# A change to a kernel

A Trainium2 kernel in raw Bass. Each change is traced through the code before it is run; then its result is given, and at the end why.

## The inputs

The reference program's inputs, by name, type and shape:

~~~text
x: float32 [4, 512, 128]
ctx_1024: float32 [4, 32, 128]
mask_Bx1xSxS2_ik1: int32 [4, 1, 512, 32]
g_xattn: float32 [4]
g_ffn: float32 [4]
L0_xattn_Wq: float32 [128, 128]
L0_xattn_bq: float32 [128]
L0_xattn_Wk: float32 [128, 128]
L0_xattn_bk: float32 [128]
L0_xattn_Wv: float32 [128, 128]
L0_xattn_bv: float32 [128]
L0_xattn_Wo: float32 [128, 128]
L0_xattn_bo: float32 [128]
L0_ffn_ln_scale: float32 [128]
L0_ffn_ln_bias: float32 [128]
L0_ffn_gate_w: float32 [8, 128]
L0_ffn_Wg: float32 [8, 128, 256]
L0_ffn_Wu: float32 [8, 128, 256]
L0_ffn_Wd: float32 [8, 256, 128]
L0_ffn_sWg: float32 [128, 256]
L0_ffn_sWu: float32 [128, 256]
L0_ffn_sWd: float32 [256, 128]
L1_xattn_ln1_g: float32 [128]
L1_xattn_ln1_b: float32 [128]
L1_xattn_ln2_g: float32 [128]
L1_xattn_ln2_b: float32 [128]
L1_xattn_Wq: float32 [128, 128]
L1_xattn_Wk: float32 [128, 128]
L1_xattn_Wv: float32 [128, 128]
L1_xattn_Wfc: float32 [128, 128]
L1_ffn_router_w: float32 [128, 8]
L1_ffn_w1: float32 [8, 128, 512]
L1_ffn_w2: float32 [8, 512, 128]
L1_ffn_bias: float32 [1, 1, 128]
L2_xattn_Wv: float32 [8, 8]
L2_xattn_Wk: float32 [8, 8]
L2_xattn_Wq: float32 [8, 8]
L2_xattn_Wout: float32 [128, 128]
L2_xattn_bout: float32 [128]
L2_ffn_router_w: float32 [8, 128]
L2_ffn_expert_bias: float32 [8]
L2_ffn_w1: float32 [8, 256, 128]
L2_ffn_w3: float32 [8, 256, 128]
L2_ffn_w2: float32 [8, 128, 256]
L2_ffn_sw1: float32 [2, 256, 128]
L2_ffn_sw3: float32 [2, 256, 128]
L2_ffn_sw2: float32 [2, 128, 256]
L3_xattn_Wq: float32 [128, 128]
L3_xattn_bq: float32 [128]
L3_xattn_Wv: float32 [128, 128]
L3_xattn_bv: float32 [128]
L3_ffn_Wr: float32 [128, 8]
L3_ffn_W1: float32 [8, 128, 512]
L3_ffn_b1: float32 [8, 512]
L3_ffn_W2: float32 [8, 512, 128]
L3_ffn_b2: float32 [8, 128]
~~~

## The kernel

This version passes the check below. Parts that the changes do not touch are left out, as marked.

~~~python
import concourse.bass as bass
from concourse import mybir
from contextlib import ExitStack
F32 = mybir.dt.float32
BF16 = mybir.dt.bfloat16
I32 = mybir.dt.int32
U32 = mybir.dt.uint32
ALU = mybir.AluOpType
ACT = mybir.ActivationFunctionType
AX = mybir.AxisListType
P = 128
B, S, D, KEYS = 4, 512, 128, 32
TOK = B * S
# ... lines 14 to 20 left out
E = 8
EPS = 1e-5
LAYERS = 4
TOPK = [2, 2, 2, 1]
WIDE = 512
FC = [2, 4, 2, 4]
# ... lines 27 to 29 left out
ROW = P + 1
NOWHERE = 2 * TOK
TILES = [(k * TOK + E * (P - 1)) // P for k in TOPK]
TILES[1] = SEG * CAP // P
MAXT = max(TILES)
RING = 4
TURN = 2 * RING
def flamingo(nc, x_d, ctx_d, mask_d, cols_d, rows_d, attnw_d, small_d, w1_d, w2_d, b1_d, b2_d, out_d):
    ctx = ExitStack()
    with ctx:
        def sb(name, shape, dt=F32):
            return ctx.enter_context(nc.sbuf_tensor(name, shape, dt))
        def sem(name):
            return ctx.enter_context(nc.semaphore(name))
        x = sb("x", [P, NTILE, D])
        ctx_sb = sb("ctx_sb", [P, D])
        ctxn = sb("ctxn", [P, D])
# ... lines 47 to 53 left out
        blockw = sb("blockw", [P, 3, P])
        tg = sb("tg", [P, 8])
        brow = sb("brow", [P, P])
        w1 = [sb("w1_0", [P, E + 1, WIDE]), sb("w1_1", [P, E, WIDE]), sb("w1_2", [P, E + 2, WIDE])]
# ... lines 58 to 64 stand in the diff
        vblk = sb("vblk", [P, B, NC, VW])
        v3 = sb("v3", [KEYS, B, D])
        xn = sb("xn", [P, GT, D])
        xT = sb("xT", [P, S])
# ... lines 69 to 73 left out
        xn2 = sb("xn2", [P, GT, D])
# ... lines 75 to 87 left out
        topi = sb("topi", [P, GT, 8], U32)
# ... lines 89 to 95 left out
        pos = sb("pos", [P, NTILE, 2], U32)
# ... lines 97 to 106 left out
        valid = sb("valid", [P, MAXT])
# ... lines 108 to 111 left out
        pad_r = sb("pad_r", [1, E], I32)
        gat = sb("gat", [P, 2, S])
        hsh = sb("hsh", [P, 4, S])
        xg = sb("xg", [P, RING, ROW])
# ... lines 116 to 124 stand in the diff
        before = sb("before", [P, P], BF16)
        onesb = sb("onesb", [P, P], BF16)
        ones = sb("ones", [1, P])
        minus_half = sb("minus_half", [P, 2 * GT])
# ... lines 129 to 135 left out
        seg_at = sb("seg_at", [P, TILES[1]])
        zeros = sb("zeros", [P, ROW])
        bank = [ctx.enter_context(nc.psum_tensor(f"bank{i}", [P, 512], F32)) for i in range(8)]
        slots = nc.dram_tensor("slots", [E * REGION, ROW], F32, kind="Internal").ap()
        slots1 = nc.dram_tensor("slots1", [SEG * CAP, ROW], F32, kind="Internal").ap()
        result = nc.dram_tensor("result", [2 * TOK, D], F32, kind="Internal").ap()
        C = {n: cols[:, i:i + 1] for i, n in enumerate(
            ["bq0", "bk0", "ln1_g", "ln1_b", "ln2_g", "ln2_b", "ffn_g", "ffn_b", "bq3", "bv3"])}
        router = [cols[:, 10 + E * l:10 + E * (l + 1)] for l in range(LAYERS)]
        R = {n: i * P for i, n in enumerate(["bv0", "bo0", "bo2", "bv3", "ffn1"])}
# ... lines 146 to 151 left out
        SCALE = [HD ** -0.5, HD ** -0.5, D ** -0.5, 1.0]
# ... lines 153 to 159 left out
        ld_w = [sem(f"ld_w{l}") for l in range(LAYERS)]
# ... lines 161 to 164 left out
        names = [
            "c_stat", "c_root", "c_norm", "c_t", "c_T", "c_k", "c_kT", "c_v", "c_blk",
            "a_stat", "a_root", "r_stat", "r_root", "stat2", "root2", "p_self",
            "a_sc", "a_sc2", "a_xt", "a_xT", "a_q", "a_qT", "a_s", "a_sub", "a_exp", "a_pt", "a_pT", "a_pv", "a_o",
            "a_ot", "a_oT", "a_pr", "a_x", "x_done",
# ... lines 170 to 176 stand in the diff
        filled = [sem(f"filled{q}") for q in range(RING)]
        put = [sem(f"put{q}") for q in range(RING)]
        back = [sem(f"back{g}") for g in range(NG)]
# ... lines 180 to 186 stand in the diff
            return 16 * sum(len(range(q, TILES[i], n)) for i in range(l))
        def g_at(l, g):
            return l * NG + g
        def n_at(l, n):
            return l * NTILE + n
        PERIOD = [GT, GT, GT, 3]
        AT = [dict(context=-4, combine=-8, stats=-8, scale=-7, tokens=-6, queries=-5,
                   next_context=20, stats_r=9, scale_r=10, stats2=10, tokens_r=11, scale2=11, tokens_r2=12, logits=12, pick=13,
                   ranks=13, place=14, scatter=14),
              dict(combine=-8, stats=-8, scale=-7, stats2=-6, scale2=-5, tokens=-4, queries=-3,
                   next_context=20, stats_r=9, scale_r=10, tokens_r=11, logits=11, pick=12, ranks=12, place=13, scatter=13),
              dict(combine=-8, stats=-8, scale=-7, tokens=-6, queries=-5,
                   next_context=20, stats_r=9, scale_r=10, tokens_r=11, logits=11, pick=12, ranks=12, place=13, scatter=13),
              dict(combine=-8, stats=-8, scale=-7, tokens=-6, queries=-5,
                   stats_r=5, scale_r=6, tokens_r=7, logits=8, pick=8, ranks=9, place=9, scatter=10)]
# ... lines 202 to 207 left out
        def last_step(l):
            return max(AT[l]["place"], AT[l]["scatter"] + 3) + PERIOD[l] * (NG - 1)
        def walk(l, tile, pieces, part=None):
            for s in range(min(AT[l].values()), last_step(l) + 1):
# ... lines 212 to 216 left out
                if part is not None and FIRST_PART[l] <= s < FIRST_PART[l] + len(shared_parts(l)):
                    part(l, *shared_parts(l)[s - FIRST_PART[l]])
        def rest_of_parts(l, part, between=None):
# ... lines 220 to 222 left out
            if between is not None:
# ... lines 224 to 226 left out
        def numbers(engine, table, start, n, top):
            return nc.values_load_multi_w_load_instructions(
                table[0:1, bass.ds(start, n) if not isinstance(start, int) else slice(start, start + n)],
                engines=[engine], min_val=0, max_val=top,
                skip_runtime_bounds_check_because="the table's entries are clamped when it is made")[1]
        def steps(eng, tiles, step, engine=None):
            def experts_of(first, k, n):
                if engine is None:
                    return {}
                if engine[1] == 1:
                    return {k + i: (first + i) // RING if isinstance(first, int) else first + (k + i) // RING
                            for i in range(n)}
                return dict(zip(range(k, k + n), numbers(engine[0], tab_e, first, n, E - 1)))
            turns = (tiles - 1 - RING) // TURN
            e = experts_of(0, 0, RING)
            for s in range(RING):
                step(s, s, e)
            with eng.Fori(0, turns) as turn:
                first = turn * (TURN // RING) if engine is not None and engine[1] == 1 else turn * TURN + (RING - 2)
                e = experts_of(first, RING - 2, TURN + 2)
                for k in range(RING, RING + TURN):
                    step(turn * TURN + k, k, e, True)
            s = RING + turns * TURN
            e = experts_of(s - 2, s - 2, tiles - s + 2)
            for s in range(s, tiles + 2):
                step(s, s, e)
        block = ctx.enter_context(nc.Block())
        @block.sync
        def _(sp):
            x_rows = x_d.rearrange("(t p) d -> p t d", p=P)
            sp.dma_start(ctx_sb[:], ctx_d).then_inc(ld_ctx, 16)
            sp.dma_start(x[:, 0:GT], x_rows[:, 0:GT]).then_inc(ld_x, 16)
            sp.dma_start(cols[:], cols_d).then_inc(ld_small, 16)
            sp.dma_start(attnw[:, 0:4], attnw_d[:, 0:4]).then_inc(ld_small, 16)
            sp.dma_start(rows[:], rows_d.to_broadcast([P, 5 * P + 16])).then_inc(ld_small, 16)
            sp.dma_start(x[:, GT:], x_rows[:, GT:]).then_inc(ld_more_x, 16)
            sp.dma_start(mask_i, mask_d).then_inc(ld_mask, 16)
            sp.dma_start(attnw[:, 4:], attnw_d[:, 4:]).then_inc(ld_attn, 16)
            sp.dma_start(w1[0][:], w1_d[0]).then_inc(ld_w[0], 16)
            sp.dma_start(w2[0][:, 0:(E + 1) * 2], w2_d[0]).then_inc(ld_w[0], 16)
            sp.wait_ge(const, 1)
            sp.dma_start(slots1.rearrange("(t p) d -> p t d", p=P),
                         zeros[:].unsqueeze(1).to_broadcast([P, SEG * CAP // P, ROW])).then_inc(zero_done, 16)
            for h in range(HEADS):
                sp.dma_start(small[h * HD:(h + 1) * HD], small_d).then_inc(ld_heads, 16)
            for l in (1, 2):
                sp.dma_start(w1[l][:], w1_d[l]).then_inc(ld_w[l], 16)
                sp.dma_start(w2[l][:], w2_d[l]).then_inc(ld_w[l], 16)
            for l in range(LAYERS):
                src = slots1 if l == 1 else slots
                if l != 1:
                    npad = sum(1 for i in range(l + 1) if i != 1)
                    sp.wait_ge(Z["m_pad"], npad)
                    for r in numbers(mybir.EngineType.SP, pad_r, 0, E, E * REGION - P):
                        sp.dma_start(slots[bass.ds(r, P), :], zeros[:]).then_inc(padded, 16)
                    sp.wait_ge(padded, 16 * E * npad)
                else:
                    sp.wait_ge(zero_done, 16)
                sp.wait_ge(scat[l], 16 * TOPK[l] * NTILE)
                sp.wait_ge(Z["m_tab"], l + 1)
                base = tile_base(l)
                def load(s, k, q, r):
                    if k >= RING:
                        sp.wait_ge(Z["t_x"], s + (base - RING + 1))
                        sp.wait_ge(Z["t_id"], s + (base - RING + 1))
                    sp.dma_start(xg[:, q, :], src[bass.ds(r, P), :]).then_inc(filled[q], 16)
                def starts(first, n):
                    if l == 1:
                        return [(first + i) * P for i in range(n)]
                    return numbers(mybir.EngineType.SP, tab_r, first, n, E * REGION - P)
                n = TILES[l]
                turns = n // RING - 1
                for s, r in enumerate(starts(0, RING)):
                    load(s, s, s, r)
                with sp.Fori(0, turns) as turn:
                    for k, r in enumerate(starts(turn * RING + RING, RING)):
                        load(turn * RING + (RING + k), RING, k, r)
                s = RING * (turns + 1)
# ... lines 305 to 307 left out
                for q in range(RING):
                    sp.wait_ge(put[q], ring_base(l + 1, q))
                for g in range(NG):
                    for k in range(TOPK[l]):
                        r0 = k * TOK + g * S
                        sp.dma_start(pay[:, k, g * GT:(g + 1) * GT, 0:D],
                                     result[r0:r0 + S, :].rearrange("(t p) d -> p t d", p=P)).then_inc(back[g], 16)
                if l == 0:
# ... lines 316 to 322 stand in the diff
                sp.dma_start(out_d[g * S:(g + 1) * S, :].rearrange("(t p) d -> p t d", p=P),
                             x[:, g * GT:(g + 1) * GT]).then_inc(out_done, 16)
            sp.wait_ge(out_done, 16 * NG)
        @block.gpsimd
        def _(pool):
            pool.memset(zeros[:], 0.0).then_inc(const, 1)
            pool.memset(ident[:], 0.0)
# ... lines 330 to 345 left out
            pool.iota(pay[:, :, :, D], [[TOK, 2], [P, NTILE]], base=0, channel_multiplier=1, allow_small_or_imprecise_dtypes=True)
            pool.drain()
            pool.affine_select(out=ident[:], in_=ident[:], compare_op=ALU.not_equal, fill=1.0, base=0,
# ... lines 349 to 371 left out
            def roots(i, lo, hi, done):
                pool.tensor_scalar(shift[i][:, lo:hi], mv[i][:, lo:hi, 0], -1.0, None, ALU.mult)
                own(pool.tensor_scalar(rstd[i][:, lo:hi], mv[i][:, lo:hi, 1], EPS, None, ALU.add))
                own(pool.tensor_tensor(rstd[i][:, lo:hi], rstd[i][:, lo:hi], minus_half[:, lo:hi], ALU.pow))
                pool.tensor_tensor(shift[i][:, lo:hi], shift[i][:, lo:hi], rstd[i][:, lo:hi],
                                   ALU.mult).then_inc(done, 1)
# ... lines 378 to 392 left out
            def scatter_rows(k, half):
                def scatter(l, g):
                    if k >= TOPK[l]:
                        return
                    pool.wait_ge(Z["r_pos"], g_at(l, g) + 1)
                    if k == 1:
                        pool.wait_ge(Z["r_rows"], g_at(l, g) + 1)
                    if l == 1 and g == 0 and k == half == 0:
                        pool.wait_ge(zero_done, 16)
                    for t in range(g * GT + half * GT // 2, g * GT + (half + 1) * GT // 2):
                        pool.indirect_dma_start(
                            out=(slots1 if l == 1 else slots)[:, :],
                            out_offset=bass.IndirectOffsetOnAxis(ap=pos[:, t, k:k + 1], axis=0),
                            in_=pay[:, k, t, :], in_offset=None,
                            bounds_check=(SEG * CAP if l == 1 else E * REGION) - 1, oob_is_err=False).then_inc(scat[l], 16)
                return scatter
# ... lines 409 to 411 left out
            for l in range(LAYERS):
                at = AT[l]
                walk(l, lambda l, s: None, [
                    (at["stats"], GROUPS, root),
                    (at["context"] if l == 0 else 0, (0,) if l == 0 else (), context),
                    (at["stats_r"], GROUPS, root_routed),
                    *([(at["stats2"], GROUPS, root2)] if l < 2 else []),
# ... lines 419 to 437 stand in the diff
            def context(l, g=0):
                src = ctxTn if l == 1 else ctxT
                out = bank[5]
                if l == 0:
                    pe.wait_ge(ld_ctx, 16)
                    pe.transpose(out[:, 0:P], ctx_sb[:], ident[:])
                    pe.wait_ge(Z["c_norm"], 1)
                    pe.transpose(out[:, P:2 * P], ctxn[:], ident[:]).then_inc(Z["c_t"], 1)
# ... lines 446 to 468 left out
            def transpose_tokens(l, g):
# ... lines 470 to 473 left out
                for t in range(GT):
                    last = pe.transpose(bank[0][:, t * P:(t + 1) * P], xn[:, t, :], ident[:])
# ... lines 476 to 481 left out
            def tile(l, s):
                if l == 3:
                    return
                if 0 <= s - 1 < NTILE:
# ... lines 486 to 490 left out
                    for c in range(NC):
                        last = pe.transpose(bank[4][:, c * P:(c + 1) * P], pt[:, c, :], ident[:])
# ... lines 493 to 503 left out
                if 0 <= s - 4 < NTILE:
# ... lines 505 to 508 left out
                    pe.transpose(bank[5][:, 0:P], o[:, n % 2, :], ident[:]).then_inc(Z["a_ot"], 1)
# ... lines 510 to 561 left out
            def transpose_routed2(l, g):
                pe.wait_ge(Z["r_sc2"], g + 1)
                pe.wait_ge(Z["r_xT"], g_at(l, g) + 1)
                for t in range(GT):
                    last = pe.transpose(bank[1][:, t * P:(t + 1) * P], xn2[:, t, :], ident[:])
# ... lines 567 to 582 left out
            def ranks(l, g):
# ... lines 584 to 587 left out
                def add(out, w, counts, n, start=False, stop=False):
                    if l == 1:
                        return pe.matmul(out, w[:], counts.to_broadcast([P, n, 2, E]), start=start, stop=stop)
                    for k in range(TOPK[l]):
                        last = pe.matmul(out, w[:], counts[:, :, k:k + 1, :].to_broadcast([P, n, 2, E]),
                                         start=start and k == 0, stop=stop and k == TOPK[l] - 1)
                    return last
                pe.matmul(out, onesb[:], row_base[l == 1][:].unsqueeze(1).to_broadcast([P, GT, 2, E]), start=True, stop=False)
                for u in range(g):
                    add(out, onesb, gsum[:, u:u + 1], GT)
                for t in range(GT - 1):
                    add(out[:, t + 1:], onesb, picks[:, g, t:t + 1], GT - 1 - t)
                last = add(out, before, picks[:, g], GT, stop=True)
                if g == NG - 1:
                    total = bank[BANK_R[l][2]][:, GT * SEG:(GT + 1) * SEG].rearrange("p (t k e) -> p t k e", t=1, k=2)
                    for u in range(g):
                        add(total, onesb, gsum[:, u:u + 1], 1, start=u == 0)
                    for t in range(GT):
                        last = add(total, onesb, picks[:, g, t:t + 1], 1, stop=t == GT - 1)
                last.then_inc(Z["r_rank"], 1)
            def spread_tables(l):
                if l == 1:
                    return
                n = TILES[l]
# ... lines 612 to 614 left out
            def shared(l, g, i):
                n = 2 * (NG * grown(NSH, l) + NSH[l] * g) + i
                if i < 2 * NSH[l]:
                    j, c = i // 2, i % 2
                    if g == 0 and i == 0:
                        pe.wait_ge(ld_w[l], 32)
# ... lines 621 to 623 left out
                    pe.matmul(bank[2 + c][:], w1[l][:, E + j, c * P:(c + 1) * P], xfT[:, g * S:(g + 1) * S],
                              start=True, stop=True)
                    pe.matmul(bank[4 + c][:], w1[l][:, E + j, (2 + c) * P:(3 + c) * P], xfT[:, g * S:(g + 1) * S],
# ... lines 627 to 634 left out
                    for c in range(i):
                        last = pe.matmul(bank[6 + g % 2][:, t * P:(t + 1) * P], hsh[:, c, t * P:(t + 1) * P],
                                         w2[l][:, E * 2 + c, :], start=c == 0, stop=c == i - 1)
                last.then_inc(Z["s_y"], 1)
# ... lines 639 to 645 stand in the diff
                    pe.wait_ge(filled[q], (s + (RING - q)) * (16 // RING) + ring_base(l, q))
# ... lines 647 to 686 stand in the diff
            for l in range(LAYERS):
                three = GROUPS if l == 3 else ()
                at = AT[l]
                walk(l, tile, [
# ... lines 691 to 699 left out
                pe.wait_ge(ld_w[l], 16 * (4 if l == 3 else 2))
                rest_of_parts(l, shared, spread_tables)
                pe.wait_ge(Z["m_tab"], l + 1)
                experts(l)
        @block.scalar
        def _(act):
            def context(l, g=0):
                src = bank[5]
                if l == 0:
# ... lines 709 to 711 left out
                    act.copy(ctxT[:], src[:, 0:P])
                    act.activation(ctxTn[:], src[:, P:2 * P], ACT.Identity, bias=C["ln1_b"],
                                       scale=C["ln1_g"])
                    act.drain()
                    for i, keys in enumerate((ctxT, ctxTn)):
                        for b in range(B):
                            last = act.copy(ctxR[:, i, b], keys[:, b * KEYS:(b + 1) * KEYS].unsqueeze(1)
                                            .to_broadcast([P, HC, KEYS]))
                    last.then_inc(Z["c_T"], 1)
                act.wait_ge(Z["c_k"], l + 1)
                if l in (0, 3):
                    act.activation(kT[:], src[:, 0:P], ACT.Identity,
                                   bias=C["bk0" if l == 0 else "bv3"]).then_inc(Z["c_kT"], 1)
                else:
                    act.copy(kT[:], src[:, 0:P]).then_inc(Z["c_kT"], 1)
            def next_context(l, g):
                context(l + 1)
            def scale(dst, src, i, lo, done):
                for t in range(GT):
                    last = act.activation(dst(t), src(t), ACT.Identity, bias=shift[i][:, lo + t:lo + t + 1],
# ... lines 732 to 741 left out
            def scale_routed(l, g):
                act.wait_ge(Z["r_root"], g_at(l, g) + 1)
                scale(lambda t: pay[:, 0, g * GT + t, 0:D], lambda t: x[:, g * GT + t, :], 0, GT, Z["r_sc"])
            def scale_routed2(l, g):
# ... lines 746 to 748 left out
                scale(lambda t: xn2[:, t, :], lambda t: pay[:, 0, g * GT + t, 0:D], 1, GT, Z["r_sc2"])
            def copy_tokens(l, g):
# ... lines 751 to 753 left out
                if l == 1:
                    act.activation(xT[:], bank[0][:], ACT.Identity, bias=C["ln2_b"], scale=C["ln2_g"]).then_inc(Z["a_xT"], 1)
                else:
                    act.copy(xT[:], bank[0][:]).then_inc(Z["a_xT"], 1)
            def copy_queries(l, g):
                act.wait_ge(Z["a_q"], g_at(l, g) + 1)
                if l in (0, 3):
                    act.activation(qT[:, g % 2], bank[0][:], ACT.Identity,
                                   bias=C["bq0" if l == 0 else "bq3"]).then_inc(Z["a_qT"], 1)
                else:
                    act.copy(qT[:, g % 2], bank[0][:]).then_inc(Z["a_qT"], 1)
            def tile(l, s):
                if l == 3:
                    return
                if 0 <= s - 1 < NTILE:
# ... lines 769 to 772 left out
                    act.copy(probT[:, n % 2].rearrange("p c n -> p (c n)"), bank[4][:]).then_inc(Z["a_pT"], 1)
                if 0 <= s - 4 < NTILE:
# ... lines 775 to 778 left out
                    act.copy(oT[:, n % 2, :], bank[5][:, 0:P]).then_inc(Z["a_oT"], 1)
# ... lines 780 to 785 left out
            def copy3(l, g):
                act.wait_ge(Z["a_pt"], n_at(3, g) + 1)
                act.wait_ge(Z["a_pr"], n_at(3, g))
                act.copy(probT[0:KEYS, 0].rearrange("p t n -> p (t n)"), bank[4][0:KEYS, :]).then_inc(Z["a_pT"], 1)
            def copy_routed(l, g):
                act.wait_ge(Z["r_xt"], g_at(l, g) + 1)
                act.copy(xfT[:, g * S:(g + 1) * S], bank[1][:]).then_inc(Z["r_xT"], 1)
                if TOPK[l] == 2:
                    act.wait_ge(Z["r_sc"], g_at(l, g) + 1)
                    act.copy(pay[:, 1, g * GT:(g + 1) * GT, 0:D],
                             pay[:, 0, g * GT:(g + 1) * GT, 0:D]).then_inc(Z["r_rows"], 1)
            def copy_routed2(l, g):
# ... lines 798 to 800 left out
                act.activation(xnT[:], bank[1][:], ACT.Identity, bias=C["ffn_b"], scale=C["ffn_g"]).then_inc(Z["r_xT2"], 1)
# ... lines 802 to 804 left out
            def shared(l, g, i):
                if i < 2 * NSH[l]:
                    n, c = 2 * (NG * grown(NSH, l) + NSH[l] * g) + i, i % 2
                    act.wait_ge(Z["s_h"], n + 1)
                    if n >= 2:
                        act.wait_ge(Z["s_act"], n - 1)
# ... lines 811 to 854 stand in the diff
                walk(l, tile, [
                    (at["context"] if l == 0 else 0, (0,) if l == 0 else (), context),
                    (at["next_context"] if l < 3 else 0, (0,) if l < 3 else (), next_context),
# ... lines 858 to 862 left out
                    (at["scale_r"], GROUPS, scale_routed),
                    (at["tokens_r"], GROUPS, copy_routed),
                    *([(at["scale2"], GROUPS, scale_routed2),
                       (at["tokens_r2"], GROUPS, copy_routed2)] if l == 0 else [])], shared)
                exp_logits(l)
                rest_of_parts(l, shared)
                experts(l)
        @block.vector
        def _(dve):
            dve.wait_ge(const, 2)
            def statistics(i, src, lo, done):
                dve.drain()
# ... lines 875 to 890 left out
            def stats2(l, g):
                if g_at(l, g):
                    dve.wait_ge(Z["root2"], g_at(l, g))
                if l == 0:
                    dve.wait_ge(Z["r_sc"], g + 1)
                    statistics(1, lambda t: pay[:, 0, g * GT + t, 0:D], GT, Z["stat2"])
# ... lines 897 to 899 left out
            def prepare(l, g):
                dve.wait_ge(ld_mask, 16)
                dve.tensor_scalar(maskT[:], mask_i, 0.0, -1e20, ALU.is_equal, ALU.mult)
                dve.wait_ge(tg_done, 1)
                dve.tensor_scalar(brow[:], rows[:, R["ffn1"]:R["ffn1"] + P], tg[:, 5:6], None, ALU.mult)
            def context(l, g=0):
                if l == 0:
# ... lines 907 to 911 left out
                    dve.tensor_scalar(ctxn[:], ctx_sb[:], mv[0][:, GT, 0:1], rstd[0][:, GT:GT + 1], ALU.subtract,
                                      ALU.mult).then_inc(Z["c_norm"], 1)
                    dve.tensor_copy(vblk[:, :, :, HC * HD:VW].rearrange("p b c j -> p (b c) j"),
                                    chunkmask[:].unsqueeze(1).to_broadcast([P, B * NC, HC]))
                if l == 2:
                    dve.wait_ge(ld_heads, 16 * HEADS)
                    for i in range(3):
                        last = dve.tensor_tensor(blockw[:, i, :].rearrange("p (h e) -> p h e", h=HEADS),
                                                 small[:, i, :].unsqueeze(1).to_broadcast([P, HEADS, HD]),
                                                 headmask[:].unsqueeze(2).to_broadcast([P, HEADS, HD]), ALU.mult)
                    last.then_inc(blk_done, 1)
                if l < 3:
                    dve.wait_ge(Z["c_kT"], l + 1)
                    for b in range(B):
                        dve.tensor_tensor(kblk[:, b],
                                          kT[:, b * KEYS:(b + 1) * KEYS].unsqueeze(1).to_broadcast([P, HEADS, KEYS]),
                                          headmask[:].unsqueeze(2).to_broadcast([P, HEADS, KEYS]), ALU.mult)
                    dve.wait_ge(Z["c_v"], l + 1)
                    for b in range(B):
                        last = dve.tensor_tensor(
                            vblk[:, b, :, 0:HC * HD].rearrange("p c (j d) -> p c j d", j=HC),
                            bank[6][:, b * P:(b + 1) * P].rearrange("p (c j d) -> p c j d", c=NC, j=HC),
                            chunkmask[:].unsqueeze(1).unsqueeze(3).to_broadcast([P, NC, HC, HD]), ALU.mult)
# ... lines 935 to 941 left out
            def tile(l, s):
                if l == 3:
                    return
                if 0 <= s - 6 < NTILE:
                    dve.wait_ge(Z["a_pr"], n_at(l, s - 6) + 1)
                    dve.scalar_tensor_tensor(x[:, s - 6, :], bank[7][:, 0:P], tg[:, l:l + 1], x[:, s - 6, :],
                                             ALU.mult, ALU.add).then_inc(Z["a_x"], 1)
# ... lines 949 to 961 left out
                if norm:
                    if M >= 2:
                        dve.wait_ge(Z["a_ot"], M - 1)
                    dve.tensor_tensor(o[:, p, :].rearrange("p (c j d) -> p c j d", c=NC, j=HC),
                                      pv[:, :, 0:HC * HD].rearrange("p c (j d) -> p c j d", j=HC),
                                      rinv[:, p, :].rearrange("p (c j) -> p c j", c=NC).unsqueeze(3)
                                      .to_broadcast([P, NC, HC, HD]), ALU.mult).then_inc(Z["a_o"], 1)
# ... lines 969 to 981 left out
            def norm3(l, g):
# ... lines 983 to 987 left out
                dve.tensor_tensor(prob[:, 0, 0:GT, :], prob[:, 0, 0:GT, :],
                                  rinv[:, 1, 0:GT].unsqueeze(2).to_broadcast([P, GT, KEYS]),
                                  ALU.mult).then_inc(Z["a_o"], 1)
            def into_x3(l, g):
                dve.wait_ge(Z["a_pr"], n_at(3, g) + 1)
                xs = x[:, g * GT:(g + 1) * GT].rearrange("p t d -> p (t d)")
                dve.scalar_tensor_tensor(xs, bank[6][:], tg[:, 3:4], xs, ALU.mult, ALU.add).then_inc(Z["a_x"], 1)
# ... lines 995 to 1006 left out
            def place_rows(l, g):
# ... lines 1008 to 1016 left out
                with nc.allow_low_precision(reason="counts up to 4, and whole numbers below 2 ** 24"):
# ... lines 1018 to 1020 left out
                    dve.tensor_reduce(pos[:, g * GT:(g + 1) * GT, :], place[:], AX.X, ALU.add).then_inc(Z["r_pos"], 1)
            def weights(l):
# ... lines 1023 to 1046 left out
                dve.tensor_scalar(wts[:], wts[:], tg[:, 4 + l:5 + l], None, ALU.mult)
            def tables(l):
                dve.tensor_tensor(ex[:], top[:], top[:, :, 0:1].to_broadcast([P, NTILE, 8]),
                                  ALU.subtract).then_inc(Z["r_top"], 1)
                if l == 1:
                    dve.tensor_copy(count[:], bank[1][:, GT * SEG:(GT + 1) * SEG])
                    dve.drain()
                    n = TILES[1]
                    dve.tensor_tensor(valid[:, 0:n].rearrange("p (e k j) -> p e k j", e=E, k=2),
                                      count[:].rearrange("p (k e) -> p e k", k=2).unsqueeze(3).to_broadcast([P, E, 2, CAP // P]),
                                      seg_at[:].rearrange("p (e k j) -> p e k j", e=E, k=2), ALU.is_gt)
                    dve.drain()
                    dve.tensor_scalar(away[:, 0:n], valid[:, 0:n], -float(NOWHERE), float(NOWHERE), ALU.mult,
                                      ALU.add).then_inc(Z["m_tab"], 1)
                    dve.drain()
                    return
                n = TILES[l]
# ... lines 1064 to 1066 left out
                dve.tensor_tensor(pad_f[:], cnt, region0[:], ALU.add)
                dve.tensor_tensor(cmp1[:], cnt.unsqueeze(2).to_broadcast([P, E, NTILE]),
                                  slot128[:].unsqueeze(1).to_broadcast([P, E, NTILE]), ALU.is_gt)
                dve.drain()
                dve.tensor_copy(pad_r[:], pad_f[0:1, :]).then_inc(Z["m_pad"], 1)
                dve.tensor_reduce(ntil[:], cmp1[:], AX.X, ALU.add)
                dve.drain()
                dve.tensor_tensor(cmp2[:], upper[:], ntil[:].unsqueeze(1).to_broadcast([P, E, E]), ALU.mult)
                dve.drain()
                dve.tensor_reduce(cum[:], cmp2[:], AX.X, ALU.add)
# ... lines 1077 to 1081 left out
                dve.tensor_reduce(te[:], ge_in[:], AX.X, ALU.add)
                dve.tensor_tensor(tw[:], ge_in[:], ntil[:], ALU.mult)
                dve.drain()
                dve.tensor_reduce(tb[:], tw[:], AX.X, ALU.add)
# ... lines 1086 to 1089 left out
                dve.tensor_tensor(tw[:], ge_ex[:], cnt, ALU.mult)
                dve.drain()
                dve.tensor_scalar(tb[:], tb[:], float(NTILE - 1), None, ALU.min)
                dve.tensor_reduce(tn[:], tw[:], AX.X, ALU.add)
                dve.drain()
                dve.scalar_tensor_tensor(tb[:], tn[:], 0.0, tb[:], ALU.is_gt, ALU.mult)
                dve.drain()
                dve.scalar_tensor_tensor(start[:], te[:], float(REGION // P), tb[:], ALU.mult, ALU.add)
                dve.scalar_tensor_tensor(fill[:], tb[:], -float(P), tn[:], ALU.mult, ALU.add)
                dve.drain()
                dve.tensor_scalar(diagonals[:, 0, 0:n], ident[:, 0:n], te[:], None, ALU.mult)
                dve.tensor_scalar(diagonals[:, 1, 0:n], ident[:, 0:n], start[:], None, ALU.mult)
                dve.tensor_scalar(diagonals[:, 2, 0:n], ident[:, 0:n], fill[:], float(P), ALU.mult,
# ... lines 1103 to 1106 left out
                dve.tensor_scalar(tab_r[:, 0:n], spread[0:1, 1], float(P), None, ALU.mult)
                dve.tensor_scalar(valid[:, 0:n], spread[:, 2], part[:], None, ALU.is_gt).then_inc(Z["m_tab"], 1)
                dve.drain()
                dve.tensor_scalar(away[:, 0:n], valid[:, 0:n], -float(NOWHERE), float(NOWHERE), ALU.mult, ALU.add)
                dve.drain()
            def shared(l, g, i):
                m = (0 if l == 0 else NG) + g
                if i < 2 * NSH[l]:
# ... lines 1115 to 1118 left out
                    dve.tensor_tensor(hsh[:, i, :], gat[:, c, :], bank[4 + c][:], ALU.mult).then_inc(Z["s_act"], 1)
                    return
                dve.wait_ge(Z["s_y"], m + 1)
                xs = x[:, g * GT:(g + 1) * GT].rearrange("p t d -> p (t d)")
                dve.scalar_tensor_tensor(xs, bank[6 + g % 2][:], tg[:, 4 + l:5 + l], xs, ALU.mult,
                                         ALU.add).then_inc(Z["s_x"], 1)
# ... lines 1125 to 1178 stand in the diff
                for k in range(TOPK[l]):
                    for t in range(g * GT, (g + 1) * GT):
                        last = dve.scalar_tensor_tensor(x[:, t, :], pay[:, k, t, 0:D], wts[:, t, k:k + 1], x[:, t, :],
                                                        ALU.mult, ALU.add)
                    dve.drain()
                if l == 1:
                    xs = x[:, g * GT:(g + 1) * GT]
                    dve.tensor_tensor(xs, xs, brow[:].unsqueeze(1).to_broadcast([P, GT, D]), ALU.add)
# ... lines 1187 to 1191 left out
            for l in range(LAYERS):
# ... lines 1193 to 1205 left out
                if l == 3:
                    dve.wait_ge(ld_w[3], 16 * 4)
# ... lines 1208 to 1212 left out
def kernel(**inputs):
# ... lines 1214 to 1218 left out
    def columns(*names):
        return [a[n].reshape(P, 1) for n in names]
    def wide(*parts):
        return c(np.concatenate(parts, axis=2).transpose(1, 0, 2))
    def tall(w):
        e, f, d = w.shape
        return c(w.reshape(e, f // P, P, d).transpose(2, 0, 1, 3).reshape(P, e * (f // P), d))
    def stack(*ws):
        return np.concatenate([w if w.ndim == 3 else w[None] for w in ws], axis=0)
    cols = c(np.concatenate(columns("L0_xattn_bq", "L0_xattn_bk", "L1_xattn_ln1_g", "L1_xattn_ln1_b", "L1_xattn_ln2_g",
                                    "L1_xattn_ln2_b", "L0_ffn_ln_scale", "L0_ffn_ln_bias", "L3_xattn_bq", "L3_xattn_bv")
                            + [a["L0_ffn_gate_w"].T, a["L1_ffn_router_w"], a["L2_ffn_router_w"].T, a["L3_ffn_Wr"]], axis=1))
    rows = c(np.concatenate([a["L0_xattn_bv"], a["L0_xattn_bo"], a["L2_xattn_bout"], a["L3_xattn_bv"],
                             a["L1_ffn_bias"].reshape(-1), a["L2_ffn_expert_bias"], a["g_xattn"], a["g_ffn"]])[None])
    attnw = c(np.stack([a["L0_xattn_Wq"].T, a["L0_xattn_Wk"].T, a["L0_xattn_Wv"].T, a["L0_xattn_Wo"].T,
                        a["L1_xattn_Wq"], a["L1_xattn_Wk"], a["L1_xattn_Wv"], a["L1_xattn_Wfc"],
                        a["L2_xattn_Wout"].T, a["L3_xattn_Wq"], a["L3_xattn_Wv"]], axis=1))
    small = c(np.stack([a["L2_xattn_Wq"].T, a["L2_xattn_Wk"].T, a["L2_xattn_Wv"].T], axis=1))
    T = lambda w: w.transpose(0, 2, 1)
    w1 = [wide(stack(a["L0_ffn_Wg"], a["L0_ffn_sWg"]), stack(a["L0_ffn_Wu"], a["L0_ffn_sWu"])),
          wide(a["L1_ffn_w1"]),
          wide(stack(T(a["L2_ffn_w1"]), T(a["L2_ffn_sw1"])), stack(T(a["L2_ffn_w3"]), T(a["L2_ffn_sw3"]))),
          wide(a["L3_ffn_W1"])]
    w2 = [tall(stack(a["L0_ffn_Wd"], a["L0_ffn_sWd"])), tall(a["L1_ffn_w2"]),
          tall(stack(T(a["L2_ffn_w2"]), T(a["L2_ffn_sw2"]))), tall(a["L3_ffn_W2"])]
# ... lines 1244 to 1250 stand in the diff
    out = nc.dram_tensor("out_0", (TOK, D), F32, kind="ExternalOutput").ap()
    flamingo(nc, h["x"], h["ctx"], h["mask"], h["cols"], h["rows"], h["attnw"], h["small"],
             [h[f"w1_{l}"] for l in range(LAYERS)], [h[f"w2_{l}"] for l in range(LAYERS)], h["b1"], h["b2"], out)
    got = run_bass_kernel_spmd(nc, [{f"in_{n}": v for n, v in arrays.items()}], core_ids=[0])
    return got.results[0]["out_0"].reshape(B, S, D)
~~~

## The check

Each version is built for the chip and then run in the instruction-level simulator with its race detector on. The run must end, and the outputs must be finite and agree with the reference within bounds. A version can fail by a data race, a semaphore race, a deadlock, NaN or inf, wrong values, a read of memory that it has not written, or a refusal by the build. The simulator fills memory that was never written with NaN and refuses most reads of bytes that still belong to an earlier tile.

## Change 1, to the kernel above

~~~diff
--- before.py
+++ after.py
@@ -58,7 +58,7 @@
         w2 = [sb("w2_0", [P, E * 4, D]), sb("w2_1", [P, E * 4, D]), sb("w2_2", [P, (E + 2) * 2, D])]
         w1.append(w1[0])
         w2.append(w2[0])
-        b1 = w1[1][:].rearrange("p e n -> p (e n)")
+        b1 = sb("b1", [P, E * WIDE // P])
         b2 = w2[1][:, 0:E].rearrange("p c n -> p (c n)")
         kT = sb("kT", [P, P])
         kblk = sb("kblk", [P, B, HEADS, KEYS])
@@ -116,9 +116,9 @@
         xgT = xnT[:, 0:2 * P].rearrange("p (b n) -> p b n", b=2)
         hid = hsh[:, 0:2]
         pre = hsh[:, 2:4]
-        hidT = gat[:].rearrange("p b (c n) -> p b c n", c=4)
+        wide = gat[:]
         ysb = xn2
-        row = sb("row", [P, RING], U32)
+        row = sb("row", [P, TURN], U32)
         ident = sb("ident", [P, P])
         headmask = sb("headmask", [P, HEADS])
         chunkmask = sb("chunkmask", [P, HC])
@@ -170,7 +170,7 @@
             "r_sc", "r_rows", "r_sc2", "r_xt", "r_xT", "r_xt2", "r_xT2", "r_lg", "r_top", "r_ex", "r_pick", "r_rank", "r_pos",
             "m_pad", "m_diag", "m_row", "m_tab",
             "s_h", "s_gate", "s_act", "s_y", "s_x",
-            "t_x", "t_xT", "t_h", "t_pre", "t_hid", "t_ht", "t_hT", "t_y", "t_ysb", "t_id", "t_go"]
+            "t_x", "t_xT", "t_w", "t_h", "t_pre", "t_hid", "t_y", "t_ysb", "t_id", "t_go"]
         Z = {n: sem(n) for n in names}
         scat = [sem(f"scat{l}") for l in range(LAYERS)]
         padded = sem("padded")
@@ -180,7 +180,7 @@
         out_done = sem("out_done")
         def grown(per_layer, l):
             return sum(per_layer[:l])
-        PRE = [TILES[0], 0, TILES[2], TILES[3]]
+        PRE = [TILES[0], 0, TILES[2], 0]
         def tile_base(l, counts=TILES):
             return grown(counts, l)
         def ring_base(l, q, n=RING):
@@ -316,7 +316,7 @@
                     sp.dma_start(w1[3][:, 0:E], w1_d[3]).then_inc(ld_w[3], 16)
                     sp.dma_start(w2[3][:, 0:4 * E], w2_d[3]).then_inc(ld_w[3], 16)
                 if l == 1:
-                    sp.dma_start(b1, b1_d.to_broadcast([P, E * WIDE])).then_inc(ld_w[3], 16)
+                    sp.dma_start(b1[:], b1_d).then_inc(ld_w[3], 16)
                     sp.dma_start(b2, b2_d.to_broadcast([P, E * D])).then_inc(ld_w[3], 16)
             for g in range(NG):
                 sp.wait_ge(Z["x_done"], g + 1)
@@ -419,19 +419,20 @@
                     *[(at["scatter"] + 2 * k + half, GROUPS, scatter_rows(k, half))
                       for k in range(TOPK[l]) for half in range(2)]])
                 base = tile_base(l)
-                def scatter(s, q):
+                def scatter(s, i):
+                    q = i % RING
                     pool.wait_ge(Z["t_ysb"], s + (base + 1))
                     pool.wait_ge(Z["t_id"], s + (base + 1))
                     pool.sem_inc(Z["t_go"], 1)
                     pool.indirect_dma_start(
-                        out=result[:, :], out_offset=bass.IndirectOffsetOnAxis(ap=row[:, q:q + 1], axis=0),
+                        out=result[:, :], out_offset=bass.IndirectOffsetOnAxis(ap=row[:, i:i + 1], axis=0),
                         in_=ysb[:, q, :], in_offset=None,
                         bounds_check=2 * TOK - 1, oob_is_err=False).then_inc(put[q], 16)
-                with pool.Fori(0, TILES[l] // RING) as turn:
-                    for q in range(RING):
-                        scatter(turn * RING + q, q)
-                for s in range(TILES[l] // RING * RING, TILES[l]):
-                    scatter(s, s % RING)
+                with pool.Fori(0, TILES[l] // TURN) as turn:
+                    for i in range(TURN):
+                        scatter(turn * TURN + i, i)
+                for s in range(TILES[l] // TURN * TURN, TILES[l]):
+                    scatter(s, s % TURN)
         @block.tensor
         def _(pe):
             pe.wait_ge(const, 2)
@@ -639,7 +640,6 @@
             def experts(l):
                 base = tile_base(l)
                 nf = FC[l]
-                w1f = w1[l][:].rearrange("p e n -> p (e n)")
                 w2f = w2[l][:].rearrange("p c n -> p (c n)")
                 def transpose_x(s, k):
                     q = k % RING
@@ -647,40 +647,32 @@
                     if k >= 2:
                         pe.wait_ge(Z["t_xT"], s + (base - 1))
                     pe.transpose(bank[k % 2][:, 0:P], xg[:, q, 0:D], ident[:]).then_inc(Z["t_x"], 1)
-                def first(s, k, e):
+                def first(s, k):
+                    p = k % 2
                     pe.wait_ge(Z["t_xT"], s + (base + 1))
+                    pe.wait_ge(Z["t_w"], s + (base + 1))
                     if k >= 2:
-                        pe.wait_ge(Z["t_hid"] if l != 3 else Z["t_pre"],
-                                   s + (base - 1) if l != 3 else s + (tile_base(3, PRE) - 1))
-                    pe.matmul(bank[2 + k % 2][:], xgT[:, k % 2, :], w1f[:, bass.ds(e * WIDE, WIDE)],
-                              start=True, stop=True).then_inc(Z["t_h"], 1)
-                def transpose_h(s, k):
+                        pe.wait_ge(Z["t_hid"], s + (base - 1))
+                    for c in range(WIDE // P):
+                        last = pe.matmul(bank[2 + p][:, c * P:(c + 1) * P], wide[:, p, c * P:(c + 1) * P], xgT[:, p, :],
+                                         start=True, stop=True)
+                    last.then_inc(Z["t_h"], 1)
+                def second(s, k, e):
+                    pe.wait_ge(Z["t_hid"], s + (base + 1))
                     if l == 1 and k == 0:
                         pe.wait_ge(Z["c_blk"], l + 2)
-                    pe.wait_ge(Z["t_hid"], s + (base + 1))
-                    if k >= 2:
-                        pe.wait_ge(Z["t_hT"], s + (base - 1))
-                    for c in range(nf):
-                        last = pe.transpose(bank[4 + k % 2][:, c * P:(c + 1) * P], hid[:, k % 2, c * P:(c + 1) * P],
-                                            ident[:])
-                    last.then_inc(Z["t_ht"], 1)
-                def second(s, k, e):
-                    pe.wait_ge(Z["t_hT"], s + (base + 1))
                     if k >= 2:
                         pe.wait_ge(Z["t_ysb"], s + (base - 1))
                     for c in range(nf):
-                        last = pe.matmul(bank[6 + k % 2][:, 0:D], hidT[:, k % 2, c, :],
+                        last = pe.matmul(bank[6 + k % 2][:, 0:D], hid[:, k % 2, c * P:(c + 1) * P],
                                          w2f[:, bass.ds(e * (nf * D) + c * D, D)], start=c == 0, stop=c == nf - 1)
                     last.then_inc(Z["t_y"], 1)
                 n = TILES[l]
-                transpose_x(0, 0)
                 def step(s, k, e, full=False):
+                    if full or 0 <= k - 1 < n:
+                        first(s - 1, k - 1)
                     if full or k < n:
-                        first(s, k, e[k])
-                    if full or k + 1 < n:
-                        transpose_x(s + 1, k + 1)
-                    if full or 0 <= k - 1 < n:
-                        transpose_h(s - 1, k - 1)
+                        transpose_x(s, k)
                     if full or 0 <= k - 2 < n:
                         second(s - 2, k - 2, e[k - 2])
                 steps(pe, n, step, (mybir.EngineType.PE, l))
@@ -811,44 +803,36 @@
                     act.activation(gat[:, c, :], bank[2 + c][:], ACT.Silu).then_inc(Z["s_gate"], 1)
             def experts(l):
                 base = tile_base(l)
-                pbase = tile_base(l, PRE)
+                nf = FC[l]
                 def copy_x(s, k):
                     act.wait_ge(Z["t_x"], s + (base + 1))
                     if k >= 2:
                         act.wait_ge(Z["t_h"], s + (base - 1))
                     act.copy(xgT[:, k % 2, :], bank[k % 2][:, 0:P]).then_inc(Z["t_xT"], 1)
-                def function(s, k):
+                def function(s, k, e):
                     p = k % 2
+                    act.wait_ge(Z["t_h"], s + (base + 1))
                     if l in (0, 2):
-                        act.wait_ge(Z["t_h"], s + (base + 1))
                         if k >= 2:
                             act.wait_ge(Z["t_hid"], s + (base - 1))
                         act.activation(pre[:, p, 0:256], bank[2 + p][:, 0:256], ACT.Silu).then_inc(Z["t_pre"], 1)
                         return
                     if k >= 2:
-                        act.wait_ge(Z["t_ht"], s + (base - 1))
+                        act.wait_ge(Z["t_y"], s + (base - 1))
                     if l == 1:
-                        act.wait_ge(Z["t_h"], s + (base + 1))
                         act.activation(hid[:, p, :], bank[2 + p][:], ACT.Gelu_apprx_tanh).then_inc(Z["t_hid"], 1)
-                    else:
-                        act.wait_ge(Z["t_pre"], s + (pbase + 1))
-                        act.activation(hid[:, p, :], pre[:, p, :], ACT.Gelu).then_inc(Z["t_hid"], 1)
-                def copy_h(s, k):
-                    p = k % 2
-                    act.wait_ge(Z["t_ht"], s + (base + 1))
-                    if k >= 2:
-                        act.wait_ge(Z["t_y"], s + (base - 1))
-                    act.copy(hidT[:, p].rearrange("p c n -> p (c n)"), bank[4 + p][:]).then_inc(Z["t_hT"], 1)
+                        return
+                    for c in range(nf):
+                        last = act.activation(hid[:, p, c * P:(c + 1) * P], bank[2 + p][:, c * P:(c + 1) * P], ACT.Gelu,
+                                              bias=b1[:, bass.ds(e * nf + c, 1)])
+                    last.then_inc(Z["t_hid"], 1)
                 n = TILES[l]
-                copy_x(0, 0)
                 def step(s, k, e, full=False):
-                    if full or k + 1 < n:
-                        copy_x(s + 1, k + 1)
-                    if l == 3 and (full or 0 <= k - 1 < n):
-                        copy_h(s - 1, k - 1)
                     if full or k < n:
-                        function(s, k)
-                steps(act, n, step)
+                        copy_x(s, k)
+                    if full or 0 <= k - 1 < n:
+                        function(s - 1, k - 1, e.get(k - 1))
+                steps(act, n, step, (mybir.EngineType.Activation, l) if l == 3 else None)
             for l in range(LAYERS):
                 three = GROUPS if l == 3 else ()
                 at = AT[l]
@@ -1125,54 +1109,44 @@
             def experts(l):
                 base = tile_base(l)
                 pbase = tile_base(l, PRE)
-                nf = FC[l]
+                w1f = w1[l][:].rearrange("p e n -> p (e n)")
                 n = TILES[l]
                 def ids(s, k):
-                    q = k % RING
+                    q, i = k % RING, k % TURN
                     dve.wait_ge(filled[q], (s + (RING - q)) * (16 // RING) + ring_base(l, q))
-                    if k >= RING:
-                        dve.wait_ge(put[q], (s - q) * (16 // RING) + ring_base(l, q))
-                    dve.scalar_tensor_tensor(row[:, q:q + 1], xg[:, q, D:D + 1], valid[:, bass.ds(s, 1)],
+                    dve.scalar_tensor_tensor(row[:, i:i + 1], xg[:, q, D:D + 1], valid[:, bass.ds(s, 1)],
                                              away[:, bass.ds(s, 1)], ALU.mult, ALU.add).then_inc(Z["t_id"], 1)
+                def stage(s, k, e):
+                    if k >= 2:
+                        dve.wait_ge(Z["t_h"], s + (base - 1))
+                    dve.tensor_scalar(wide[:, k % 2, :], w1f[:, bass.ds(e * WIDE, WIDE)], 1.0, None,
+                                      ALU.mult).then_inc(Z["t_w"], 1)
                 def gate_up(s, k):
                     p = k % 2
                     dve.wait_ge(Z["t_pre"], s + (pbase + 1))
                     if k >= 2:
-                        dve.wait_ge(Z["t_ht"], s + (base - 1))
+                        dve.wait_ge(Z["t_y"], s + (base - 1))
                     dve.tensor_tensor(hid[:, p, 0:256], pre[:, p, 0:256], bank[2 + p][:, 256:512], ALU.mult).then_inc(Z["t_hid"], 1)
-                def bias(s, k, e):
-                    p = k % 2
-                    dve.wait_ge(Z["t_h"], s + (base + 1))
-                    if k >= 2:
-                        dve.wait_ge(Z["t_hid"], s + (base - 1))
-                    dve.tensor_tensor(pre[:, p, :], bank[2 + p][:], b1[:, bass.ds(e * WIDE, WIDE)], ALU.add).then_inc(Z["t_pre"], 1)
-                def copy_h(s, k):
-                    p = k % 2
-                    dve.wait_ge(Z["t_ht"], s + (base + 1))
-                    if k >= 2:
-                        dve.wait_ge(Z["t_y"], s + (base - 1))
-                    dve.tensor_copy(hidT[:, p, 0:nf].rearrange("p c n -> p (c n)"), bank[4 + p][:, 0:nf * P]).then_inc(Z["t_hT"], 1)
                 def copy_y(s, k, e):
                     p, q = k % 2, k % RING
                     dve.wait_ge(Z["t_y"], s + (base + 1))
+                    if k >= RING:
+                        dve.wait_ge(put[q], (s - q) * (16 // RING) + ring_base(l, q))
                     if l == 3:
                         dve.tensor_tensor(ysb[:, q, :], bank[6 + p][:, 0:D], b2[:, bass.ds(e * D, D)], ALU.add).then_inc(Z["t_ysb"], 1)
                     else:
                         dve.tensor_copy(ysb[:, q, :], bank[6 + p][:, 0:D]).then_inc(Z["t_ysb"], 1)
                 def step(s, k, e, full=False):
-                    if l == 3 and (full or k < n):
-                        bias(s, k, e[k])
-                    if l != 3 and (full or 0 <= k - 1 < n):
-                        copy_h(s - 1, k - 1)
-                    if l in (0, 2) and (full or k < n):
-                        gate_up(s, k)
                     if full or k < n:
+                        stage(s, k, e[k])
                         ids(s, k)
+                    if l in (0, 2) and (full or 0 <= k - 1 < n):
+                        gate_up(s - 1, k - 1)
                     if full or 0 <= k - 2 < n:
                         copy_y(s - 2, k - 2, e.get(k - 2))
                     if k == 0:
                         weights(l)
-                steps(dve, n, step, (mybir.EngineType.DVE, l) if l == 3 else None)
+                steps(dve, n, step, (mybir.EngineType.DVE, l))
             def combine(l, g):
                 dve.wait_ge(back[g], 16 * sum(TOPK[:l + 1]))
                 dve.drain()
@@ -1244,7 +1218,7 @@
     arrays = {"x": c(a["x"].reshape(TOK, D)), "ctx": c(a["ctx_1024"].reshape(B * KEYS, D)),
               "mask": c(a["mask_Bx1xSxS2_ik1"].reshape(TOK, KEYS).T), "cols": cols, "rows": rows, "attnw": attnw,
               "small": small, **{f"w1_{l}": w1[l] for l in range(LAYERS)}, **{f"w2_{l}": w2[l] for l in range(LAYERS)},
-              "b1": c(a["L3_ffn_b1"].reshape(1, -1)), "b2": c(a["L3_ffn_b2"].reshape(1, -1))}
+              "b1": c(a["L3_ffn_b1"].reshape(-1, P).T), "b2": c(a["L3_ffn_b2"].reshape(1, -1))}
     nc = bacc.Bacc("TRN2", target_bir_lowering=False, num_devices=1)
     h = {n: nc.dram_tensor(f"in_{n}", v.shape, mybir.dt.from_np(v.dtype), kind="ExternalInput").ap()
          for n, v in arrays.items()}
~~~

### Trace

1. Hunks, in order.
 - `b1` becomes its own `[P, 32]` tensor instead of a view of `w1[1]`.
 - `hidT` goes; `wide = gat[:]`; `row` grows from 4 to 8 columns.
 - Semaphores: `t_ht`, `t_hT` go, `t_w` comes. `PRE[3]` becomes 0.
 - SP loads `b1[:]` directly.
 - Pool scatter is unrolled by TURN = 8 and uses `row[:, i]`, `ysb[:, q]`.
 - PE: `first` uses `wide` as the stationary operand, four matmuls into bank 2+p; `transpose_h` goes; `second` reads `hid`.
 - ACT: `function` applies the layer 3 bias and takes expert numbers; `copy_h` goes.
 - DVE: `stage` is new; the `put` wait moves from `ids` to `copy_y`; `bias` and `copy_h` go; expert numbers are loaded on every layer.
 - Host: `b1` is transposed.

2. Layout of the new product. `matmul(bank[2+p][:, cP:(c+1)P], wide[:, p, cP:(c+1)P], xgT[:, p, :])` gives hidden unit by token. `second` takes `hid[:, p, cP:(c+1)P]` as stationary, hidden on the partitions, against `w2f` chunk e·nf+c. For layers 0 and 2, columns 0:256 are gate chunks 0 and 1, and 256:512 are up chunks. `gate_up` writes chunks 0 and 1, and nf = 2. The layout agrees.

3. Do four `start=True` matmuls in one bank spoil each other? The Trainium skill (PSUM page) says `first_mm` clears the bits of the bank, not its data. Each column group is one matmul with no later accumulation, so the earlier chunks survive.

4. Bias: host `reshape(-1, P).T` puts unit c·128+p of expert e at column e·4+c, row p. ACT reads `b1[:, bass.ds(e * nf + c, 1)]`, nf = 4, a `[P, 1]` column. Its load is covered, since ACT first waits on `t_h`, and PE waits `ld_w[3]` ≥ 64 before any layer 3 `t_h`.

5. Waits of the pipeline. At step s, PE does `first(s-1)`, `transpose_x(s)`, `second(s-2)`; ACT does `copy_x(s)`, `function(s-1)`; DVE does `stage(s)`, `ids(s)`, `gate_up(s-1)`, `copy_y(s-2)`.
 - For s = 2: `stage(2)` needs `t_h` of tile 0, from PE step 1.
 - `first(1)` needs `t_xT` and `t_w` of tile 1, from step 1 on ACT and DVE.
 - `second(0)` needs `t_hid` of tile 0, from `function(0)` or `gate_up(0)` in step 1.
 - `copy_y(0)` needs `t_y` of tile 0, from PE step 2.

 No cycle appears. `t_pre` counts only layers 0 and 2 now, and `PRE` says so.

6. Reuse of `wide` over layers. ACT's next write to `gat` is in a later `shared`, after its `function` has waited for `t_h` of every tile. DVE's next `stage(0)` follows `copy_y` waits on `t_y` of every tile, and PE finishes matmuls in program order. Those bytes are safe. Other aliases of `gat` in left-out lines cannot be checked.

7. `row`. DVE writes column k % 8 with s = turn·8+k, and Pool reads column i with s = turn·8+i, so they name the same column. The reuse distance is 8 tiles. Its safety now depends on the `put` wait in `copy_y`: row 8 of the first trip belongs to tile 0, and `copy_y(4)` at step 6 waits `put[0]` ≥ 16 before `ids(8)` at step 8. That closes for tile 8.

8. The same wait must protect `ysb`. The lines are `if k >= RING: dve.wait_ge(put[q], ...)`, then a write of `ysb[:, q, :]`. Which k does `copy_y` receive? `steps` runs `for k in range(RING, RING + TURN): step(turn * TURN + k, k, e, True)`, so k is 4 to 11 on every trip, and the call is `copy_y(s - 2, k - 2, ...)`. The value inside is 2 to 9.
 - TILES[0] = (4096 + 1016) // 128 = 39, so turns = (39 − 5) // 8 = 4.
 - Trip 0, k−2 = 2, 3: tiles 2 and 3, no wait. Slots 2 and 3 are fresh, so none is due.
 - Trip 0, k−2 = 6: tile 6 waits `put[2]` ≥ (6−2)·4 = 16, tile 2's scatter.
 - Trip 1, k−2 = 2, 3: tiles 10 and 11, and again no wait is emitted, because 2 and 3 are below RING. The slots hold tiles 6 and 7, whose scatters read `ysb[:, 2]` and `ysb[:, 3]`.
 - Trip 1, k−2 = 4: tile 12 waits `put[0]`.
 - Trips 2 and 3 skip the wait for tiles 18, 19, 26 and 27.

 The old `ids` got k itself, 4 to 11, so its `k >= RING` held on each loop trip. Moving the condition into a function called with k−2 lost two of eight.

9. Does anything else order tile 6's scatter before DVE writes tile 10? Candidates:
 - `copy_y(8)` and `copy_y(9)` wait `put[0]` and `put[1]`, other semaphores for tiles 4 and 5.
 - `filled[2]` for tile 10 depends on `t_x` and `t_id`, not on `put`.
 - `t_y` comes from PE, whose `second` waits `t_ysb` and `t_hid`.
 - Pool's waits and `t_go` concern issue; the DMA page of the Trainium skill states that only a DMA's full semaphore count shows completion.

 None closes it. The indirect DMA's read of `ysb[:, 2]` and DVE's write of it are unordered, in layer 0 already.

10. `tab_e` on ACT in layer 3. `steps(act, n, step, (mybir.EngineType.Activation, l) ...)` calls `numbers` on `tab_e` before its first step. PE has `pe.wait_ge(Z["m_tab"], l + 1)` before `experts(l)`. ACT's printed tail is `exp_logits(l)`, `rest_of_parts(l, shared)`, `experts(l)`, and the diff adds no wait. `r_top`, if `exp_logits` waits for it, is raised at the start of `tables`, ahead of the table's writes. The bodies of `exp_logits` and `rest_of_parts` are left out, but nothing printed orders this read, so a second race, with stale layer 2 experts, is likely.

11. `stage` makes DVE read `w1[l]`. For layers 0 and 2 with shared experts, DVE waits on PE work that waited `ld_w`. Layer 3 has `dve.wait_ge(ld_w[3], 16 * 4)`. For layer 1 no printed DVE wait on `ld_w[1]` precedes the read; lines 1193 to 1205 are left out, so this stays open.

12. Operands: `tensor_scalar` with a register offset in SBUF, immediate 1.0, fp32, is ordinary. SBUF growth is 144 bytes a partition.

13. Weighing. Step 8 is fixed in the emitted instructions, occurs in layer 0, and rests on printed lines only. Step 10 comes later, in layer 3, and is of the same kind. The forecast is that the race detector reports an unordered access, first the DVE write of `ysb` for tile 10 against the scatter of tile 6. Wrong values would be only a consequence on unlucky timing.

Verdict before the run: it fails with a data race (chance of passing: 4 in 100).

### Result

The version failed with a data race.

~~~text
RaceCondition: Single-core race (core 0)
WRITE(xn2) without proper synchronization with prior op READ(xn2) that updates put2 to 32, but this WRITE only waited on put2 >= 16. The prior op is SDMA packets on SWDGE queue 0 (qPoolDynamic) engines 0,1,2,3,4,5,6,7,8,9,10,11,12,13,14,15 (#38 on engine 0).
Prior Instruction I-1060 :  PL DMACopy out=[dt.float32@result_set:[[128, 4096], [1, 128]]] in=[dt.float32@xn2_set+256:[[512, 128], [1, 128]], dt.uint32@row_set+6:[[8, 128], [1, 1]], R[Pool_val_4095_1058]] queue=qPoolDynamic mode=Copy oob_is_err=False cce_op=AluOpType.bypass single_packet=False ant_dge_precooked=False  update:S[put2]+=16
Current Instruction I-8267 : DVE TensorCopy wait:S[t_y]>=R[DVE_tmp_8239] out=[dt.float32@xn2_set+256:[[512, 128], [1, 128]]] in=[dt.float32@bank6_set:[[512, 128], [1, 128]]]  update:S[t_ysb]++1
~~~

## Trying a fix

Step 8 found this: the message's `xn2` is `ysb`, offset 256 is slot 2, and DVE only waited `put2` >= 16 where 32 was due. The loop hands `copy_y` k from 2 to 9. Steps 10 and 11 name two likely further missing waits, mended too.

~~~diff
--- before.py
+++ after.py
@@ -851,4 +851,6 @@
                 exp_logits(l)
                 rest_of_parts(l, shared)
+                if l == 3:
+                    act.wait_ge(Z["m_tab"], l + 1)
                 experts(l)
         @block.vector
@@ -1111,4 +1113,5 @@
                 pbase = tile_base(l, PRE)
                 w1f = w1[l][:].rearrange("p e n -> p (e n)")
+                dve.wait_ge(ld_w[l], 16 * (4 if l == 3 else 2))
                 n = TILES[l]
                 def ids(s, k):
@@ -1131,5 +1134,5 @@
                     p, q = k % 2, k % RING
                     dve.wait_ge(Z["t_y"], s + (base + 1))
-                    if k >= RING:
+                    if k >= 2:
                         dve.wait_ge(put[q], (s - q) * (16 // RING) + ring_base(l, q))
                     if l == 3:
~~~

Every loop trip now waits for the scatter four tiles back, which also closes `row`. Tiles 2 and 3 wait only for `ring_base(l, q)`, already reached, so no cycle arises. DVE gains the `ld_w` wait before `stage`, and ACT the `m_tab` wait before `tab_e`; both counts match those PE uses. The main risk is an alias of `gat` in left-out lines, which `stage(0)` overwrites before `weights`. A pass is likely. Chance of passing: 77 in 100.

The patched version passed the check.

The run passed; it was not run on a chip. The `k >= 2` line cures the fault and gives up none of the change. It restores every due `put` wait; those of tiles 2 and 3 name counts already reached. The `ld_w` and `m_tab` waits were guessed over left-out lines, so neither is proven needed. Step 11 says only "this stays open", so the word "likely" in the text before the patch is too strong for it. In layer 3 the DVE `ld_w[3]` wait repeats a printed one.

## Why change 1 failed

The rule is the DMA page's, applied by the detector: of a DMA's completion count only the full value shows that it is done, so where nothing else already orders the reuse, an engine may rewrite a slot that a scatter reads only after a wait for that count, its own or one that it is ordered after. Before the change `ids` made this wait on DVE ahead of `copy_y`, with k from 4 to 11, so it held on every trip. On a chip the scatter could send tile 10's rows for tile 6; that harm was not run.

The trace in hindsight. The forecast was right. Step 8 decided it, and step 9 excluded the other orderings; tile 10 against tile 6 is the reported pair.

Step 1 is false in "expert numbers are loaded on every layer": for layer 1 `experts_of` computes them by division and loads none.

Step 7 closed `row` only for tile 8. Column 6 had the same gap: `ids(14)` follows the unguarded `copy_y(10)`, so nothing printed ordered it after tile 6's scatter. The patched version's wait in `copy_y(10)` closes that too.

Step 10's second fault, ACT reading `tab_e`, rested partly on left-out bodies, and no run showed it. The patched version waits there. Step 11's doubt about layer 1 also stays unsettled here: the patched version adds a DVE wait on `ld_w[l]`.

To carry over. When a slot-reuse wait under `if k >= RING` moves into a function called with a delayed index such as `k - 2`, recount the index range that the unrolled loop passes it on every trip; the condition must hold for each index on which a slot is reused and no other wait already orders the reuse.
